# A change to a kernel

A Trainium2 kernel in raw Bass. Each change is traced through the code before it is run; then its result is given, and at the end why.

## The inputs

The reference program's inputs, by name, type and shape:

~~~text
L0_attn_resid: float32 [4, 1024, 256]
L0_attn_norm_w: float32 [256]
L0_attn_skip_w: float32 [512, 256]
L0_attn_in_w: float32 [512, 256]
L0_attn_conv_w: float32 [512, 4]
L0_attn_conv_b: float32 [512]
L0_attn_wd1: float32 [128, 512]
L0_attn_wd2: float32 [512, 128]
L0_attn_wd2_b: float32 [512]
L0_attn_wB: float32 [16, 512]
L0_attn_wC: float32 [16, 512]
L0_attn_A_log: float32 [512, 16]
L0_attn_W_D: float32 [512]
L0_attn_out_w: float32 [256, 512]
L0_ffn_Wr: float32 [256, 8]
L0_ffn_W1: float32 [8, 256, 512]
L0_ffn_V1: float32 [8, 256, 512]
L0_ffn_W2: float32 [8, 512, 256]
~~~

## The kernel

This version passes the check below. Parts that the changes do not touch are left out, as marked.

~~~python
import concourse.bass as bass
from concourse import mybir
from contextlib import ExitStack
F32 = mybir.dt.float32
I32 = mybir.dt.int32
ALU = mybir.AluOpType
ACT = mybir.ActivationFunctionType
AX = mybir.AxisListType
P = 128
BATCH, SEQ, D = 4, 1024, 256
E, N, R, TAPS = 512, 16, 128, 4
EXPERTS, FF, TOPK = 8, 512, 2
EPS = 1e-5
TOKENS = BATCH * SEQ
KD, KE = D // P, E // P
CH = 256
SUB = CH // P
CHUNKS = TOKENS // CH
CPB = SEQ // CH
TT = TOKENS // P
# ... lines 21 to 28 stand in the diff
B_PLACES = {
    0: [0, 0, 1, 2, 2, 4, 4, 8, 8, 10, 14, 17, 18, 18, 18, 25, 28, 30],
    1: [1, 2, 2, 2, 4, 4, 8, 10, 10, 10, 10, 10, 17, 17, 18, 24, 28, 29],
# ... lines 32 to 39 stand in the diff
    14: [3, 3, 3, 8, 16],
    15: [3, 6, 6, 9, 18],
    "other": [3, 3, 3, 15, 17],
# ... lines 43 to 53 stand in the diff
LAST_GATE = (25, 27)
DVE_CONV = (0, 2)
EXP_SLOTS, STATE_SLOTS, PART_SLOTS, ROW_PAIRS = 4, 4, 2, 4
# ... lines 57 to 66 stand in the diff
        for place, kind in zip(table.get(c, table["other"]), kinds):
            at[place].append((kind + (chunk,)) if len(kind) > 1 else (kind[0], 0, chunk))
    if c >= 1:
# ... lines 70 to 83 stand in the diff
    else:
        work = [("FA", JT), ("FC", JT), ("CP", 0), ("LL",), ("CP", 1)]
    assert len(work) == len(places)
    for place, piece in zip(places, work):
        at[place].append(piece)
# ... lines 89 to 92 left out
        for place, kind in zip(RA_PLACES, ("RA", "RC", "RD", "RP", "RB", "RE")):
            at[place].append((kind,))
    return at
def prologue():
# ... lines 97 to 99 left out
    return [("B1", 0, 0)] + b2 + convs + x2 + [("B3", 0, 0), ("B4", 0, 0), ("B4", 1, 0), ("SP", 0, 0), ("SP", 1, 0), ("DL", 0, 0), ("ST",)]
def unit(w):
    return w // (2 * N), w // N % 2, w % N
def carried(c):
    return c % CPB < CPB - 1
def carry_copies(w):
    return sum(carried(2 * k // (2 * N)) for k in range(w // 2 + 1)) if w >= 0 else 0
LATER = {
# ... lines 108 to 114 stand in the diff
    every = [place for c in range(CHUNKS) for place in pieces(c)]
    at = [[] for _ in every]
    for g, place in enumerate(every):
        for piece in place:
            at[min(g + LATER[engine].get(piece[0], 0), len(at) - 1)].append(piece)
    return at
# ... lines 121 to 123 left out
def banks_of(piece):
    kind = piece[0]
# ... lines 126 to 129 left out
    if kind == "FA":
        return (["H"] if piece[1] < JT else []) + (["G"] if piece[1] > 0 else [])
    if kind == "FB":
        return (["V"] if piece[1] >= 0 else []) + (["X"] if piece[1] + 1 < JT else [])
    if kind == "FC":
        return ["X"] if piece[1] > 0 else []
# ... lines 136 to 142 stand in the diff
    order = list(prologue())
    for c in range(CHUNKS):
        for place in pieces(c):
# ... lines 146 to 148 left out
    for piece in order:
# ... lines 150 to 154 left out
        for piece in place:
# ... lines 156 to 158 left out
def mamba_moe(nc, x, norm_w, skip_wT, in_wT, conv_w, conv_b, wd1T, wd2T, wd2_b, wBCT, A_log, W_D, out_wT,
              Wr, W1, V1, W2, ident, tri, cst, out):
    USES, ADDS = count_uses()
    ctx = ExitStack()
    with ctx:
        def sb(name, shape, dt=F32):
# ... lines 165 to 171 stand in the diff
        out_rows = out.rearrange("b l d -> (b l) d")
        w1 = sb("w1", [P, EXPERTS * WE])
        v1 = sb("v1", [P, EXPERTS * WE])
        w2 = sb("w2", [P, EXPERTS * WE])
        inw = sb("inw", [P, KD, E])
# ... lines 177 to 194 left out
        rstd = sb("rstd", [P, TT])
        nmr = sb("nmr", [P, TT])
# ... lines 197 to 208 stand in the diff
        xin = sb("xin", [P, KE, TAPS - 1 + CH])
        dg = sb("dg", [P, KE, P])
# ... lines 211 to 222 left out
        scr = sb("scr", [P, 4 * D + 3 * FF + KD * 2 * P])
        mst = sb("mst", [P, 2, D])
        cuts = [0]
        for size in (4 * D, FF, FF, FF, KD * 2 * P):
            cuts.append(cuts[-1] + size)
# ... lines 228 to 243 stand in the diff
        bank = {b: ctx.enter_context(nc.psum_tensor(f"bank{b}", [P, 512], F32)) for b in "HVXG"}
        ld_first = sem("ld_first")
        ld_small = sem("ld_small")
        ld_late = sem("ld_late")
# ... lines 248 to 257 stand in the diff
        sact = sem("sact")
        full = {b: sem("full_" + b) for b in "HVXG"}
        free = {b: sem("free_" + b) for b in "HVXG"}
# ... lines 261 to 272 left out
        dg_set = sem("dg_set")
        res_set = sem("res_set")
# ... lines 275 to 281 stand in the diff
        s_b = sem("s_b")
        s_a = sem("s_a")
# ... lines 284 to 286 left out
        s_sum = sem("s_sum")
        y_taken = sem("y_taken")
# ... lines 289 to 295 stand in the diff
        o_out = sem("o_out")
        block = ctx.enter_context(nc.Block())
        def at_least(eng, s, value):
            if value > 0:
                eng.wait_ge(s, value)
        def wait_full(eng, b, piece):
            at_least(eng, full[b], USES[b, piece] + 1)
        def wait_free(eng, b, piece):
            at_least(eng, free[b], USES[b, piece])
        def wait_taken(eng, b, piece):
            at_least(eng, free[b], USES[b, piece] + 1)
        def wait_added(eng, piece):
            at_least(eng, added, 16 * ADDS[piece])
        def wait_landed(eng, piece):
            at_least(eng, added, 16 * (ADDS[piece] + 1))
# ... lines 311 to 319 stand in the diff
            wait_full(eng, "H", ("O1", 0, c - 2))
            wait_full(eng, "V", ("O1", 0, c - 2))
        def add_delta(eng, ops, c):
            eng.wait_ge(spx, 6 * c + 6)
            wait_taken(eng, "V", ("B4", 1, c))
# ... lines 325 to 327 left out
        def _(sp):
            def load_quarter(t):
                sp.dma_start(xall[:, t:t + 8, :], x_rows[t * P:(t + 8) * P, :].rearrange("(t p) d -> p t d", p=P)).then_inc(ld_x[t // 8], 16)
            def load_chunk(c):
# ... lines 332 to 341 stand in the diff
                    sp.wait_ge(s_part, 2 * (k - ROW_PAIRS) + 2)
                if q == 0 and n == 0:
                    sp.wait_ge(brow_w, 32 * (c + 1))
                sp.dma_start(bcr[:, k % ROW_PAIRS * 2:k % ROW_PAIRS * 2 + 2, :],
                             brow_d[N * c + n:N * c + n + 2, :].unsqueeze(0).to_broadcast([P, 2, 2 * CH])).then_inc(ld_bc[k % ROW_PAIRS], 16)
            def do(piece):
# ... lines 348 to 358 left out
                elif kind == "O3":
                    s, c = piece[1], piece[2]
                    t = SUB * c + s
                    if c == CHUNKS - 1:
                        wait_taken(sp, "HV"[s], piece)
# ... lines 364 to 392 stand in the diff
                    wait_landed(sp, ("O3", 1, CHUNKS - 3 + piece[1]))
                    sp.dma_start(out_rows[t0 * P:t1 * P, :], acc[t0 * P:t1 * P, :]).then_inc(o_out, 16)
                elif kind == "LL":
                    wait_landed(sp, ("FC", JT))
                    wait_full(sp, "G", ("FA", JT))
# ... lines 398 to 419 left out
            at = places_of("SP")
# ... lines 421 to 429 left out
        def _(act):
# ... lines 431 to 461 left out
            def do(piece):
# ... lines 463 to 517 left out
                elif kind == "B4":
# ... lines 519 to 526 left out
                    for i in range(2):
                        e = 2 * q + i
                        nc.scalar.activation(y1[:, e, :], bank[b][:, i * CH:(i + 1) * CH], ACT.Abs,
                                             bias=db[:, e:e + 1]).then_inc(spx, 1)
                        ins = nc.scalar.activation(delta[:, c % 2, e, :], bank[b][:, i * CH:(i + 1) * CH], ACT.Relu,
                                                   bias=db[:, e:e + 1])
# ... lines 533 to 549 left out
                elif kind == "O3":
# ... lines 551 to 553 left out
                    if c < CHUNKS - 1:
                        wait_full(act, b, piece)
                        if c > 0:
                            wait_landed(act, ("O3", 1, c - 1))
                        nc.scalar.activation(mst[:, s, :], bank[b][:, 0:D], ACT.Copy).then_inc(free[b], 1)
                elif kind == "R":
                    i = piece[1]
# ... lines 561 to 566 stand in the diff
                    if 1 <= i <= TT // 2:
                        for k, t in enumerate((2 * i - 2, 2 * i - 1)):
                            wait_full(act, "HV"[k], piece)
                            at_least(act, lgt, t - 1)
                            nc.scalar.activation(xT[:, k, :, :], bank["HV"[k]][:, 0:D].rearrange("p (k t) -> p k t", k=KD),
                                                 ACT.Copy).then_inc(free["HV"[k]], 1)
# ... lines 573 to 592 stand in the diff
                        wait_full(act, "H", piece)
                        if j > 0:
                            wait_taken(act, "V", ("FB", j - 1))
                        nc.scalar.activation(th, bank["H"][:, :], ACT.Tanh, scale=0.5).then_inc(s_th, 1)
                    if j > 0:
                        wait_full(act, "G", piece)
                        if j > 1:
                            wait_full(act, "X", ("FC", j - 1))
                        nc.scalar.activation(gT, bank["G"][:, :], ACT.Copy).then_inc(free["G"], 1)
                elif kind == "FB":
# ... lines 603 to 621 stand in the diff
                    nc.scalar.activation(Am[:, :, :], Am[:, :, :], ACT.Exp).then_inc(aprep, 1)
                if piece == ("ST",):
# ... lines 624 to 629 left out
            at = places_of("ACT")
# ... lines 631 to 641 left out
                do(piece)
        @block.gpsimd
# ... lines 644 to 656 stand in the diff
                nc.gpsimd.tensor_scalar(dg[:, e, :], idn[:, :], WD[:, e:e + 1], None, ALU.mult).then_inc(dg_set, 1)
            pool.wait_ge(aprep, 1)
            nc.gpsimd.tensor_scalar(Am[:, :, :], Am[:, :, :], -1.0, 1.0, ALU.mult, ALU.mult).then_inc(wprep, 1)
            def parts(w):
                pool.wait_ge(s_scan, 2 * w + 2)
                at_least(pool, s_sum, w - PART_SLOTS + 1)
# ... lines 663 to 668 stand in the diff
                    i = piece[1]
                    if i == 0:
                        pool.wait_ge(stat, STAT_LN[1])
# ... lines 672 to 678 left out
                if kind == "CW" and piece[2] not in DVE_CONV:
# ... lines 680 to 682 left out
                    nc.gpsimd.tensor_tensor(x2[:, c % 2, e, :], x2[:, c % 2, e, :], tap[:, 0, :], ALU.add).then_inc(cvs, 1)
                    nc.gpsimd.tensor_tensor(tap[:, 1, :], tap[:, 1, :], tap[:, 2, :], ALU.add).then_inc(cvs, 1)
                    pool.wait_ge(cvs, 2 * k + 2)
# ... lines 686 to 707 stand in the diff
                    nc.gpsimd.indirect_dma_start(
                        out=acc, out_offset=bass.IndirectOffsetOnAxis(ap=idx[:, j:j + 1], axis=0),
                        in_=tok[:, 2 + j % 2, :], in_offset=None, compute_op=ALU.add).then_inc(added, 16)
                elif kind == "O3" and piece[1] == 1 and piece[2] < CHUNKS - 1:
# ... lines 712 to 721 left out
            at = places_of("POOL")
# ... lines 723 to 732 left out
        def _(pe):
            pe.wait_ge(ld_first, 16 * FIRST_LOADS)
            def sum_parts(w):
# ... lines 736 to 739 left out
                for s in range(SUB):
                    for i in range(2):
                        mm = pe.matmul(yps[:, s, i * P:(i + 1) * P], part[:, w % PART_SLOTS, i, s * P:(s + 1) * P], idn[:, :],
# ... lines 743 to 745 left out
            def do(piece):
                kind = piece[0]
                if kind == "B1":
                    c = piece[2]
                    wait_free(pe, "G", piece)
                    for s in range(SUB):
                        pe.wait_ge(z_done, SUB * c + s + 1)
                        for k in range(KD):
                            mm = pe.transpose(bank["G"][:, k * CH + s * P:k * CH + (s + 1) * P],
# ... lines 755 to 790 left out
                elif kind == "O1":
# ... lines 792 to 794 left out
                    for q, b in enumerate("HV"):
# ... lines 796 to 799 left out
                        for s in range(SUB):
                            for i in range(2):
                                e = 2 * q + i
                                mm = pe.matmul(bank[b][:, i * CH + s * P:i * CH + (s + 1) * P], yT[:, s, e * P:(e + 1) * P], idn[:, :],
                                               start=False, stop=(s == SUB - 1 and i == 1), is_transpose=True, skip_group_check=True)
                        mm.then_inc(full[b], 1)
                elif kind == "O3":
# ... lines 807 to 813 left out
                    for k in range(KE):
                        mm = pe.matmul(bank[b][:, 0:D], y1[:, k, s * P:(s + 1) * P], outw[:, k, :],
                                       start=(k == 0), stop=(k == KE - 1))
                    mm.then_inc(full[b], 1)
                elif kind == "R":
# ... lines 819 to 821 left out
                    if i >= 2:
                        for k, t in enumerate((2 * i - 4, 2 * i - 3)):
                            wait_taken(pe, "HV"[k], ("R", i - 1))
                            for kd in range(KD):
                                mm = pe.matmul(bank["X"][:, t * EXPERTS:(t + 1) * EXPERTS], xT[:, k, kd, :], wrt[:, kd, :],
                                               start=(kd == 0), stop=(kd == KD - 1))
                            mm.then_inc(lgt, 1)
                    if 1 <= i <= TT // 2:
                        for k, t in enumerate((2 * i - 2, 2 * i - 1)):
                            wait_free(pe, "HV"[k], piece)
                            pe.wait_ge(xn_r, t + 1)
                            for kd in range(KD):
                                mm = pe.transpose(bank["HV"[k]][:, kd * P:(kd + 1) * P], tok[:, t % 4, kd * P:(kd + 1) * P], idn[:, :])
                            mm.then_inc(full["HV"[k]], 1)
                elif kind == "RP":
                    pe.wait_ge(stat, STAT_MASK)
                    pe.wait_ge(ones_set, 1)
# ... lines 839 to 849 stand in the diff
                        wait_free(pe, "H", piece)
                        for k in range(KD):
                            mm = pe.matmul(bank["H"][:, :], xT[:, j % 2, k, :], w1[:, bass.ds(col + k * FF, FF)],
                                           start=(k == 0), stop=(k == KD - 1))
                        mm.then_inc(full["H"], 1)
                    if j > 0:
                        wait_free(pe, "G", piece)
                        wait_taken(pe, "V", ("FB", j - 1))
                        for k in range(FF // P):
                            mm = pe.transpose(bank["G"][:, k * P:(k + 1) * P], vs[:, k * P:(k + 1) * P], idn[:, :])
                        mm.then_inc(full["G"], 1)
                elif kind == "FB":
                    j = piece[1]
                    if j + 1 < JT:
                        if j < 0:
                            pe.wait_ge(lgt, TT)
                        pe.wait_ge(ld_xs[(j + 1) % 2], 16 * ((j + 1) // 2 + 1))
                        wait_free(pe, "X", piece)
                        for k in range(KD):
                            mm = pe.transpose(bank["X"][:, k * P:(k + 1) * P], tok[:, (j + 1) % 2, k * P:(k + 1) * P], idn[:, :])
# ... lines 870 to 875 stand in the diff
                        mm.then_inc(full["V"], 1)
                elif kind == "FC" and piece[1] > 0:
# ... lines 878 to 883 stand in the diff
                    mm.then_inc(full["X"], 1)
            columns = {}
            for piece in prologue():
                do(piece)
            at = places_of("PE")
# ... lines 889 to 898 left out
        def _(dve):
            done = [0]
            def link(ins):
                done[0] += 1
                ins.then_inc(stat, 1)
                dve.wait_ge(stat, done[0])
# ... lines 905 to 959 left out
            def scan(w, i):
# ... lines 961 to 967 left out
                dve.wait_ge(s_a, 2 * w + i + 1)
                first = 0.0 if c % CPB == 0 else carry[:, q, n, i:i + 1]
# ... lines 970 to 976 stand in the diff
                dve.wait_ge(lgt, TT)
                link(v.tensor_copy(lg, bank["X"][:, 0:TT * EXPERTS].rearrange("p (t e) -> p t e", t=TT)))
                link(v.tensor_reduce(m1, lg, AX.X, ALU.max))
                link(v.tensor_tensor(lg, lg, wide(m1), ALU.subtract))
# ... lines 981 to 986 left out
            def router_pick(src, m, oh):
# ... lines 988 to 993 left out
                link(v.tensor_tensor(oh, cand, wide(id1), ALU.is_equal))
            def router_others():
                link(v.scalar_tensor_tensor(out=gt2.rearrange("p t e -> p (t e)"), in0=oh1.rearrange("p t e -> p (t e)"), scalar=2.0,
                                            in1=gt.rearrange("p t e -> p (t e)"), op0=ALU.mult, op1=ALU.add))
# ... lines 998 to 1010 stand in the diff
                wait_full(dve, "V", ("RP",))
                v.tensor_copy(tot, bank["V"][:, 0:TT * EXPERTS].rearrange("p (t e) -> p t e", t=TT)).then_inc(free["V"], 1)
                wait_taken(dve, "V", ("RP",))
                dve.wait_ge(ones_set, 1)
# ... lines 1015 to 1023 left out
                link(v.tensor_tensor(inc, inc, tot, ALU.subtract))
                v.tensor_tensor(slot, inc, bank["H"][:, 0:TT * EXPERTS].rearrange("p (t e) -> p t e", t=TT), ALU.add).then_inc(free["H"], 1)
                wait_taken(dve, "H", ("RP",))
            def router_slots():
# ... lines 1028 to 1046 stand in the diff
                    e, c = piece[1], piece[2]
                    first = 3 * (KE * len([k for k in DVE_CONV if k < c]) + e)
                    if kind == "CV":
                        wait_taken(dve, "G" if e < 2 else "V", ("B2", e // 2, c))
# ... lines 1051 to 1079 left out
                elif kind == "RD":
                    router_pick(gt2, m2, oh2)
                    router_scores()
                elif kind == "RB":
# ... lines 1084 to 1089 stand in the diff
                    v.scalar_tensor_tensor(out=th, in0=th, scalar=1.0, in1=bank["H"][:, :],
                                           op0=ALU.add, op1=ALU.mult).then_inc(free["H"], 1)
                elif kind == "FB" and piece[1] >= 0:
                    j = piece[1]
# ... lines 1094 to 1100 stand in the diff
                    wait_full(dve, "HV"[s], piece)
                    dve.wait_ge(ld_last, 16)
                    wait_landed(dve, ("O3", 1, CHUNKS - 2))
                    v.tensor_tensor(mst[:, s, :], bank["HV"[s]][:, 0:D], last[:, s, :], ALU.add).then_inc(free["HV"[s]], 1)
# ... lines 1105 to 1109 left out
            at = places_of("DVE")
# ... lines 1111 to 1123 left out
def kernel(L0_attn_resid, L0_attn_norm_w, L0_attn_skip_w, L0_attn_in_w, L0_attn_conv_w, L0_attn_conv_b, L0_attn_wd1,
# ... lines 1125 to 1133 left out
    arrays = {
# ... lines 1135 to 1140 left out
        "cst": np.tile(table, (P, 1)),
# ... lines 1142 to 1149 left out
~~~

## The check

Each version is built for the chip and then run in the instruction-level simulator with its race detector on. The run must end, and the outputs must be finite and agree with the reference within bounds. A version can fail by a data race, a semaphore race, a deadlock, NaN or inf, wrong values, a read of memory that it has not written, or a refusal by the build. The simulator fills memory that was never written with NaN and refuses most reads of bytes that still belong to an earlier tile.

## Change 1, to the kernel above

~~~diff
--- before.py
+++ after.py
@@ -21,8 +21,7 @@
 JT = TOKENS * TOPK // P + EXPERTS
 GROUPS = ((0, SUB), (SUB, TT))
 STAT_VAR, STAT_RMS, STAT_LN = (1, 19), (9, 27), (18, 36)
-STAT_LOGITS, STAT_MASK, STAT_END = 39, 58, 76
-SLOTS = JT * P
+STAT_LOGITS, STAT_MASK, STAT_END = 39, 58, 82
 WE = KD * FF
 assert WE == (FF // P) * D
 B_PIECES = [("B1",), ("B2", 0), ("CV", 0), ("CW", 0), ("B2", 1), ("CV", 1), ("CW", 1), ("CV", 2), ("CW", 2), ("CV", 3), ("CW", 3), ("X2",), ("B3",), ("B4", 0), ("B4", 1), ("SP", 0), ("SP", 1), ("DL",)]
@@ -32,8 +31,8 @@
     14: [3, 5, 6, 8, 8, 11, 12, 14, 14, 15, 15, 18, 21, 22, 22, 22, 28, 28],
     "other": [3, 6, 9, 9, 9, 11, 12, 14, 14, 16, 16, 18, 20, 22, 24, 24, 27, 29],
 }
-DISPATCH = {1: 5, 2: 6, 3: 5}
-FFN_TILES = {c: 7 if c < 10 else 6 for c in range(4, 15)}
+FFN_TILES = {c: {2: 4, 3: 5, 4: 5, 5: 5, 14: 5}.get(c, 6) for c in range(2, 15)}
+ROUNDS, ROUND = 8, TOPK * TT // 8
 O_PIECES = [("O2", 0), ("O2", 1), ("O1",), ("O3", 0), ("O3", 1)]
 O_PLACES = {
     1: [1, 1, 1, 7, 16],
@@ -43,11 +42,10 @@
 }
 F_PLACES = {
     0: [0, 2, 3, 7, 10, 13, 16, 16, 17, 17, 21, 21, 22, 22, 25, 27, 28, 30],
-    1: [2, 8, 14, 20, 26],
-    2: [2, 7, 12, 17, 22, 27],
-    3: [1, 6, 11, 17, 22, 29],
+    1: [2, 5, 7, 10, 12, 15, 17, 20, 23, 26],
+    2: [8, 10, 12, 14, 16, 18, 21, 23, 25, 27, 29, 31],
+    "five": [0, 2, 4, 6, 9, 11, 13, 15, 17, 19, 21, 24, 26, 28, 30],
     "six": [0, 0, 4, 7, 9, 11, 12, 12, 15, 16, 18, 23, 26, 26, 28, 29, 30, 31],
-    "seven": [0, 0, 3, 4, 7, 9, 11, 12, 12, 13, 15, 16, 18, 20, 23, 26, 26, 28, 29, 30, 31],
     15: [6, 17, 26, 26, 31],
 }
 RA_PLACES = [29, 29, 29, 30, 30, 30]
@@ -57,10 +55,8 @@
 UNITS = CHUNKS * 2 * N
 EXP_AHEAD, PART_LAG, SUM_LAG = 2, 1, 2
 DVE_DELTA = (2,)
-RING = 5
-ROW = D + 2
 FIRST_FFN, LAST_FFN = min(FFN_TILES), max(FFN_TILES)
-assert sum(FFN_TILES.values()) == JT and sum(DISPATCH.values()) == TT // 2
+assert sum(FFN_TILES.values()) == JT
 def pieces(c):
     at = [[] for _ in range(2 * N)]
     def put(table, kinds, chunk):
@@ -70,14 +66,11 @@
         put(O_PLACES, O_PIECES, c - 1)
     if c + 1 < CHUNKS:
         put(B_PLACES, B_PIECES, c + 1)
-    places = F_PLACES[c if c in F_PLACES else {6: "six", 7: "seven"}[FFN_TILES[c]]]
+    places = F_PLACES[c if c in F_PLACES else {5: "five", 6: "six"}[FFN_TILES[c]]]
     if c == 0:
         work = [("R", i) for i in range(TT // 2 + 2)]
-    elif c in DISPATCH:
-        first = sum(DISPATCH[k] for k in DISPATCH if k < c)
-        work = [("D", first + i) for i in range(DISPATCH[c])]
-        if first + DISPATCH[c] == TT // 2:
-            work.append(("FB", -1))
+    elif c == 1:
+        work = [("M", r) for r in range(ROUNDS)] + [("MF",), ("FB", -1)]
     elif c <= LAST_FFN:
         first = sum(FFN_TILES[k] for k in FFN_TILES if k < c)
         work = [(kind, first + k) for k in range(FFN_TILES[c]) for kind in ("FA", "FB", "FC")]
@@ -108,7 +101,7 @@
     "PE": {"B5": 5},
     "ACT": {"FC": 1, "B5": 6, "B4": 1, "SP": 1, "B3": 1},
     "DVE": {"FA": 1, "FB": 1, "X2": 5},
-    "POOL": {"FC": 3, "O3": 5, "CW": 1, "O2": 3, "RES": 5, "D": 1, "CV": 5, "O1": 3, "U": 5, "R": 2},
+    "POOL": {"FC": 3, "O3": 5, "CW": 1, "O2": 3, "RES": 5, "CV": 5, "O1": 3, "U": 5, "R": 2},
     "SP": {"B3": 1, "D": 2, "B1": 5, "R": 2, "FC": 1},
 }
 def places_of(engine):
@@ -136,7 +129,7 @@
     if kind == "R":
         return ["H", "V"] if 1 <= piece[1] <= TT // 2 else []
     return {"B1": ["G"], "B3": ["G"], "O1": ["H", "V"],
-            "RP": ["H", "V"]}.get(kind, [])
+            "RP": ["H", "V"], "MF": ["X"]}.get(kind, [])
 def adds(piece):
     return (piece[0] == "FC" and piece[1] > 0) or (piece[0] == "O3" and piece[1] == 1 and piece[2] < CHUNKS - 1)
 def count_uses():
@@ -165,7 +158,7 @@
             return ctx.enter_context(nc.sbuf_tensor(name, shape, dt))
         def sem(name):
             return ctx.enter_context(nc.semaphore(name))
-        xbuf = nc.dram_tensor("xbuf", (SLOTS, ROW), F32, kind="Internal").ap()
+        xt = nc.dram_tensor("xt", (TOKENS + P, D), F32, kind="Internal").ap()
         acc = nc.dram_tensor("acc", (TOKENS + P, D), F32, kind="Internal").ap()
         brow_d = nc.dram_tensor("brows", (CHUNKS * N, 2 * CH), F32, kind="Internal").ap()
         x_rows = x.rearrange("b l d -> (b l) d")
@@ -197,12 +190,11 @@
         s2 = sb("s2", [P, TT])
         nm2 = sb("nm2", [P, TT])
         r1 = sb("r1", [P, TT])
-        wid = sb("wid", [P, TT, TOPK, 2])
         ids = sb("ids", [P, TT + 1], I32)
-        meta = sb("meta", [P, JT, 2])
+        idb = sb("idb", [P, TT + 1])
+        meta = sb("meta", [P, JT])
         idx = sb("idx", [P, JT], I32)
-        sl1 = sb("sl1", [P, TT], I32)
-        sl2 = sb("sl2", [P, TT], I32)
+        whole = sb("whole", [P, TOPK * TT], I32)
         te = sb("te", [1, JT], I32)
         xch = sb("xch", [P, 2, SUB, D])
         rnT = sb("rnT", [P, 2, KD, CH])
@@ -228,16 +220,22 @@
         tok, th, vs, gT, xT = (scr[:, i:j] for i, j in zip(cuts, cuts[1:]))
         tok = tok.rearrange("p (i d) -> p i d", d=D)
         xT = xT.rearrange("p (i k t) -> p i k t", i=2, k=KD)
-        ring = [scr[:, k * TOPK * ROW:(k + 1) * TOPK * ROW].rearrange("p (i d) -> p i d", d=ROW) for k in range(RING)]
         resid = [th.rearrange("p (i d) -> p i d", d=D), vs.rearrange("p (i d) -> p i d", d=D)]
         last = th.rearrange("p (i d) -> p i d", d=D)
-        empty = gT[:, 0:ROW]
+        empty = gT[:, 0:D]
         brow = tap[0:2 * N, 0, :]
         xall = w1[:, :].rearrange("p (t d) -> p t d", t=TT)
-        rt = v1[:, :].rearrange("p (k t e) -> p k t e", k=WE * EXPERTS // (TT * EXPERTS), t=TT)
         trim = w2[:, 0:P]
         ones = w2[:, P:2 * P]
         csts = w2[:, 2 * P:2 * P + cst.shape[1]]
+        rt = w2[:, 3 * TT * EXPERTS:14 * TT * EXPERTS].rearrange("p (k t e) -> p k t e", t=TT, e=EXPERTS)
+        maps = w2[:, 14 * TT * EXPERTS:]
+        hot = [maps[:, k * ROUND * P:(k + 1) * ROUND * P].rearrange("p (t q) -> p t q", t=ROUND) for k in range(2)]
+        vals = [maps[:, 2 * ROUND * P + k * ROUND * 2 * JT:2 * ROUND * P + (k + 1) * ROUND * 2 * JT].rearrange("p (t q) -> p t q", t=ROUND)
+                for k in range(2)]
+        steps = w2[:, 5 * P:6 * P]
+        assert 2 * P + cst.shape[1] <= 5 * P and 6 * P <= 3 * TT * EXPERTS
+        score, lane, tile, back = (rt[:, 9].rearrange("p t e -> p (t e)")[:, k * TOPK * TT:(k + 1) * TOPK * TT] for k in range(4))
         ups = ctx.enter_context(nc.psum_tensor("ups", [P, 2, CH], F32))
         bps = [ctx.enter_context(nc.psum_tensor(f"bps{i}", [P, 2, CH], F32)) for i in range(2)]
         yps = ctx.enter_context(nc.psum_tensor("yps", [P, SUB, 2 * P], F32))
@@ -248,10 +246,13 @@
         ld_x = [sem(f"ld_x{i}") for i in range(4)]
         bst = sem("bst")
         ones_set = sem("ones_set")
-        ld_w = sem("ld_w")
+        ld_w1 = sem("ld_w1")
+        ld_v1 = sem("ld_v1")
+        ld_w2 = sem("ld_w2")
         ld_xch = [sem("ld_xch0"), sem("ld_xch1")]
         zero_set = sem("zero_set")
-        zeroed = sem("zeroed")
+        xt_zero = sem("xt_zero")
+        xt_out = [sem("xt_out0"), sem("xt_out1")]
         wprep = sem("wprep")
         aprep = sem("aprep")
         stat = sem("stat")
@@ -275,7 +276,9 @@
         res_out = [sem("res_out0"), sem("res_out1")]
         id_set = sem("id_set")
         added = sem("added")
-        ld_meta = sem("ld_meta")
+        hot_set = sem("hot_set")
+        val_set = sem("val_set")
+        placed = sem("placed")
         idx_set = sem("idx_set")
         brow_w = sem("brow_w")
         ld_bc = [sem(f"ld_bc{i}") for i in range(ROW_PAIRS)]
@@ -289,7 +292,6 @@
         xn_r = sem("xn_r")
         xTr = sem("xTr")
         lgt = sem("lgt")
-        disp = [sem(f"disp{i}") for i in range(RING)]
         ld_xs = [sem("ld_xs0"), sem("ld_xs1")]
         s_th = sem("s_th")
         ld_last = sem("ld_last")
@@ -311,9 +313,10 @@
         def wait_residual(eng):
             for i in range(2):
                 eng.wait_ge(res_out[i], 16 * TT // 4)
-        def wait_dispatched(eng):
-            for i in range(RING):
-                eng.wait_ge(disp[i], 32 * len(range(i, TT, RING)))
+        def wait_rows(eng):
+            eng.wait_ge(xt_zero, 16)
+            for i in range(2):
+                eng.wait_ge(xt_out[i], 16 * TT // 4)
         def wait_x2_read(eng, c):
             wait_full(eng, "G", ("B3", 0, c - 2))
             eng.wait_ge(xps, 2 * (c - 1))
@@ -332,10 +335,6 @@
                 if c >= 2:
                     wait_full(sp, "G", ("B1", 0, c - 2))
                 sp.dma_start(xch[:, c % 2, :, :], x_rows[c * CH:(c + 1) * CH, :].rearrange("(s p) d -> p s d", p=P)).then_inc(ld_xch[c % 2], 16)
-            def load_tile(j):
-                if j >= 2:
-                    wait_full(sp, "X", ("FB", j - 3))
-                sp.dma_start(tok[:, j % 2, :], xbuf[j * P:(j + 1) * P, 0:D]).then_inc(ld_xs[j % 2], 16)
             def load_rows(k):
                 c, q, n = unit(2 * k)
                 if k >= ROW_PAIRS:
@@ -364,29 +363,23 @@
                         sp.dma_start(out_rows[t * P:(t + 1) * P, :], mst[:, s, :]).then_inc(o_out, 16)
                 elif kind == "R" and piece[1] < TT // 2:
                     i = piece[1]
-                    if i < 8:
-                        sp.wait_ge(id_set, 3)
-                        a0, a1 = i * JT // 8, (i + 1) * JT // 8
-                        sp.dma_start(xbuf.rearrange("(a p) d -> p a d", p=P)[:, a0:a1, :],
-                                     empty.unsqueeze(1).to_broadcast([P, a1 - a0, ROW])).then_inc(zeroed, 16)
+                    if i == 0:
+                        sp.wait_ge(zero_set, 1)
+                        sp.dma_start(xt[TOKENS:TOKENS + P, :], empty).then_inc(xt_zero, 16)
+                    sp.wait_ge(xn_r, 2 * (i + 1))
+                    sp.dma_start(xt[2 * i * P:2 * (i + 1) * P, :].rearrange("(s p) d -> p s d", p=P),
+                                 tok[:, 2 * i % 4:2 * i % 4 + 2, :]).then_inc(xt_out[i % 2], 16)
                     sp.wait_ge(res_set, 2 * (i + 1))
                     sp.dma_start(acc[2 * i * P:2 * (i + 1) * P, :].rearrange("(s p) d -> p s d", p=P),
                                  resid[i % 2]).then_inc(res_out[i % 2], 16)
-                elif kind == "D" and piece[1] == TT // 2 - 1:
-                    sp.wait_ge(xn_r, 2 * TT)
+                elif kind == "R" and piece[1] == TT // 2:
+                    sp.dma_start(v1[:, :].rearrange("p (e k f) -> p e k f", e=EXPERTS, k=KD), V1.rearrange("e (k p) f -> p e k f", p=P)).then_inc(ld_v1, 16)
+                    sp.wait_ge(xn_r, TT)
                     sp.wait_ge(res_set, TT)
-                    sp.dma_start(w1[:, :].rearrange("p (e k f) -> p e k f", e=EXPERTS, k=KD), W1.rearrange("e (k p) f -> p e k f", p=P)).then_inc(ld_w, 16)
-                elif kind == "RE":
-                    sp.wait_ge(stat, STAT_END)
-                    sp.dma_start(v1[:, :].rearrange("p (e k f) -> p e k f", e=EXPERTS, k=KD), V1.rearrange("e (k p) f -> p e k f", p=P)).then_inc(ld_w, 16)
-                    sp.dma_start(w2[:, :].rearrange("p (e k f) -> p e k f", e=EXPERTS, k=FF // P), W2.rearrange("e (k p) f -> p e k f", p=P)).then_inc(ld_w, 16)
-                elif kind == "FB" and piece[1] == -1:
-                    wait_dispatched(sp)
-                    load_tile(0)
-                    load_tile(1)
-                    sp.dma_start(meta[:, :, :], xbuf.rearrange("(a p) d -> p a d", p=P)[:, :, D:ROW]).then_inc(ld_meta, 16)
-                elif kind == "FA" and piece[1] + 2 < JT:
-                    load_tile(piece[1] + 2)
+                    sp.dma_start(w1[:, :].rearrange("p (e k f) -> p e k f", e=EXPERTS, k=KD), W1.rearrange("e (k p) f -> p e k f", p=P)).then_inc(ld_w1, 16)
+                elif kind == "MF":
+                    wait_taken(sp, "X", piece)
+                    sp.dma_start(w2[:, :].rearrange("p (e k f) -> p e k f", e=EXPERTS, k=FF // P), W2.rearrange("e (k p) f -> p e k f", p=P)).then_inc(ld_w2, 16)
                 elif kind == "CP":
                     t0, t1 = ((0, TT - 2 * SUB), (TT - 2 * SUB, TT - SUB))[piece[1]]
                     wait_landed(sp, ("FC", JT))
@@ -561,6 +554,7 @@
                     if i < TT // 2:
                         if i >= 2:
                             wait_full(act, "V", ("R", i - 1))
+                            act.wait_ge(xt_out[i % 2], 16 * (i // 2))
                         for t in (2 * i, 2 * i + 1):
                             nc.scalar.activation(tok[:, t % 4, :], xall[:, t, :], ACT.Identity, bias=nmr[:, t:t + 1],
                                                  scale=rstd[:, t:t + 1]).then_inc(xn_r, 1)
@@ -573,20 +567,6 @@
                 elif kind == "RA":
                     act.wait_ge(stat, STAT_LOGITS)
                     nc.scalar.activation(rt[:, 1], rt[:, 0], ACT.Exp).then_inc(sact, 1)
-                elif kind == "D":
-                    for t in (2 * piece[1], 2 * piece[1] + 1):
-                        if t == 0:
-                            wait_full(act, "V", ("R", TT // 2))
-                            act.wait_ge(lgt, TT)
-                            act.wait_ge(zeroed, 16 * 8)
-                            wait_residual(act)
-                            act.wait_ge(stat, STAT_MASK)
-                            act.wait_ge(id_set, 5)
-                        if t >= RING:
-                            act.wait_ge(disp[t % RING], 32 * (t // RING))
-                        nc.scalar.activation(ring[t % RING][:, :, 0:D], xall[:, t, :].unsqueeze(1).to_broadcast([P, TOPK, D]),
-                                             ACT.Identity, bias=nmr[:, t:t + 1], scale=rstd[:, t:t + 1])
-                        nc.scalar.activation(ring[t % RING][:, :, D:ROW], wid[:, t, :, :], ACT.Copy).then_inc(xn_r, 1)
                 elif kind == "FA":
                     j = piece[1]
                     if j < JT:
@@ -603,19 +583,18 @@
                     j = piece[1]
                     if j + 1 < JT:
                         wait_full(act, "X", piece)
-                        if j < 0:
-                            wait_dispatched(act)
                         nc.scalar.activation(xT[:, (j + 1) % 2, :, :], bank["X"][:, 0:D].rearrange("p (k t) -> p k t", k=KD),
                                              ACT.Copy).then_inc(free["X"], 1)
                 elif kind == "FC" and piece[1] > 0:
                     j = piece[1] - 1
                     wait_full(act, "X", piece)
                     if j == 0:
-                        act.wait_ge(ld_meta, 16)
+                        act.wait_ge(idx_set, 2)
+                        wait_rows(act)
                     if j >= 2:
                         wait_landed(act, ("FC", j - 1))
                     nc.scalar.activation(tok[:, 2 + j % 2, :], bank["X"][:, 0:D], ACT.Identity,
-                                         scale=meta[:, j, 0:1]).then_inc(free["X"], 1)
+                                         scale=meta[:, j:j + 1]).then_inc(free["X"], 1)
             for piece in prologue():
                 if piece == ("X2", 0, 0):
                     act.wait_ge(ld_small, 16 * SMALL_LOADS)
@@ -644,13 +623,10 @@
         def _(pool):
             nc.gpsimd.memset(empty, 0.0).then_inc(zero_set, 1)
             nc.gpsimd.memset(edge[:, :, :], 0.0).then_inc(zero_set, 1)
-            nc.gpsimd.iota(ids[:, 0:TT], [[P, TT]], base=0, channel_multiplier=1).then_inc(id_set, 1)
+            nc.gpsimd.iota(ids[:, 0:TT], [[P, TT]], base=-TOKENS, channel_multiplier=1).then_inc(id_set, 1)
             nc.gpsimd.iota(ids[:, TT:TT + 1], [[P, 1]], base=TOKENS, channel_multiplier=1).then_inc(id_set, 1)
             pool.wait_ge(id_set, 2)
-            pool.wait_ge(zero_set, 1)
-            nc.gpsimd.tensor_copy(empty[:, D + 1:D + 2], ids[:, TT:TT + 1]).then_inc(id_set, 1)
-            nc.gpsimd.tensor_copy(wid[:, :, 0, 1], ids[:, 0:TT]).then_inc(id_set, 1)
-            nc.gpsimd.tensor_copy(wid[:, :, 1, 1], ids[:, 0:TT]).then_inc(id_set, 1)
+            nc.gpsimd.tensor_copy(idb[:, :], ids[:, :]).then_inc(id_set, 1)
             pool.wait_ge(ld_first, 16 * FIRST_LOADS)
             pool.wait_ge(ld_small, 16 * SMALL_LOADS)
             for e in range(KE):
@@ -663,6 +639,11 @@
                 nc.gpsimd.tensor_tensor(part[:, w % PART_SLOTS, :, :], hb[:, w % STATE_SLOTS, :, :],
                                         bcr[:, w % (2 * ROW_PAIRS), CH:2 * CH].unsqueeze(1).to_broadcast([P, 2, CH]),
                                         ALU.mult).then_inc(s_part, 1)
+            def gather(j):
+                if j >= 2:
+                    wait_full(pool, "X", ("FB", j - 3))
+                nc.gpsimd.indirect_dma_start(out=tok[:, j % 2, :], out_offset=None, in_=xt,
+                                             in_offset=bass.IndirectOffsetOnAxis(ap=idx[:, j:j + 1], axis=0)).then_inc(ld_xs[j % 2], 16)
             def do(piece):
                 kind = piece[0]
                 if kind == "R" and piece[1] < TT // 2:
@@ -686,22 +667,24 @@
                     nc.gpsimd.tensor_tensor(x2[:, c % 2, e, :], x2[:, c % 2, e, :], tap[:, 1, :], ALU.add).then_inc(conv, 1)
                 elif kind == "DL" and piece[2] not in DVE_DELTA:
                     add_delta(pool, nc.gpsimd, piece[2])
-                elif kind == "D":
-                    if piece[1] == 0:
-                        pool.wait_ge(zeroed, 16 * 8)
-                        pool.wait_ge(stat, STAT_END)
-                    for t in (2 * piece[1], 2 * piece[1] + 1):
-                        pool.wait_ge(xn_r, TT + t + 1)
-                        for k, sl in enumerate((sl1, sl2)):
-                            nc.gpsimd.indirect_dma_start(
-                                out=xbuf, out_offset=bass.IndirectOffsetOnAxis(ap=sl[:, t:t + 1], axis=0),
-                                in_=ring[t % RING][:, k, :], in_offset=None).then_inc(disp[t % RING], 16)
+                elif kind == "M":
+                    r = piece[1]
+                    at = slice(r * ROUND, (r + 1) * ROUND)
+                    which, whose = vals[r % 2][:, :, JT:2 * JT], vals[r % 2][:, :, 0:JT]
+                    pool.wait_ge(val_set, 3 * r + 1)
+                    nc.gpsimd.tensor_tensor(whose, which, back[:, at].unsqueeze(2).to_broadcast([P, ROUND, JT]), ALU.mult).then_inc(val_set, 1)
+                    pool.wait_ge(val_set, 3 * r + 2)
+                    nc.gpsimd.tensor_tensor(which, which, score[:, at].unsqueeze(2).to_broadcast([P, ROUND, JT]), ALU.mult).then_inc(val_set, 1)
+                elif kind == "FB" and piece[1] == -1:
+                    pool.wait_ge(idx_set, 2)
+                    wait_rows(pool)
+                    gather(0)
+                    gather(1)
+                elif kind == "FA" and piece[1] + 2 < JT:
+                    gather(piece[1] + 2)
                 elif kind == "FC" and piece[1] > 0:
                     j = piece[1] - 1
                     if j == 0:
-                        pool.wait_ge(ld_meta, 16)
-                        nc.gpsimd.tensor_copy(idx[:, :], meta[:, :, 1]).then_inc(idx_set, 1)
-                        pool.wait_ge(idx_set, 1)
                         wait_residual(pool)
                     wait_taken(pool, "X", piece)
                     wait_added(pool, piece)
@@ -839,11 +822,19 @@
                     for b, w in (("H", trim), ("V", ones)):
                         wait_free(pe, b, piece)
                         pe.matmul(bank[b][:, 0:TT * EXPERTS], w, rt[:, 7].rearrange("p t e -> p (t e)"), start=True, stop=True).then_inc(full[b], 1)
+                elif kind == "M":
+                    r = piece[1]
+                    pe.wait_ge(hot_set, r + 1)
+                    pe.wait_ge(val_set, 3 * r + 3)
+                    for k in range(ROUND):
+                        mm = pe.matmul(bank["X"][:, 0:2 * JT], hot[r % 2][:, k, :], vals[r % 2][:, k, :],
+                                       start=(r == 0 and k == 0), stop=(r == ROUNDS - 1 and k == ROUND - 1))
+                    mm.then_inc(placed if r < ROUNDS - 1 else full["X"], 1)
                 elif kind == "FA":
                     j = piece[1]
                     if j < JT:
                         if j == 0:
-                            pe.wait_ge(ld_w, 48)
+                            pe.wait_ge(ld_w1, 16)
                         col = pe.value_load(te[0:1, j:j + 1], min_val=0, max_val=(EXPERTS - 1) * WE)
                         columns[j] = col
                         wait_taken(pe, "X", ("FB", j - 1))
@@ -870,6 +861,8 @@
                         mm.then_inc(full["X"], 1)
                     if j >= 0:
                         wait_free(pe, "V", piece)
+                        if j == 0:
+                            pe.wait_ge(ld_v1, 16)
                         for k in range(KD):
                             mm = pe.matmul(bank["V"][:, :], xT[:, j % 2, k, :], v1[:, bass.ds(columns[j] + k * FF, FF)],
                                            start=(k == 0), stop=(k == KD - 1))
@@ -878,6 +871,8 @@
                     j = piece[1] - 1
                     wait_taken(pe, "G", ("FA", j + 1))
                     wait_free(pe, "X", piece)
+                    if j == 0:
+                        pe.wait_ge(ld_w2, 16)
                     for k in range(FF // P):
                         mm = pe.matmul(bank["X"][:, 0:D], gT[:, k * P:(k + 1) * P], w2[:, bass.ds(columns[j] + k * D, D)],
                                        start=(k == 0), stop=(k == FF // P - 1))
@@ -970,7 +965,9 @@
                 v.tensor_tensor_scan(hb[:, w % STATE_SLOTS, i, :], aexp[:, w % EXP_SLOTS, i, :], bps[w % 2][:, i, :],
                                      first, ALU.mult, ALU.add).then_inc(s_scan, 1)
             lg, gt, eq, cand, oh1, gt2, oh2, msk = (rt[:, k] for k in range(8))
-            m1, m2, id1, den = (rt[:, 8 + k].rearrange("p t e -> p (t e)")[:, 0:TT] for k in range(4))
+            m1, m2, id1, den, nt, end, off = (rt[:, 8].rearrange("p t e -> p (t e)")[:, k * TT:(k + 1) * TT] for k in range(7))
+            nt, end, off = (a[:, 0:EXPERTS] for a in (nt, end, off))
+            spot, ratio, rest, under0 = (rt[:, 10].rearrange("p t e -> p (t e)")[:, k * TOPK * TT:(k + 1) * TOPK * TT] for k in range(4))
             def wide(a):
                 return a.unsqueeze(2).to_broadcast([P, TT, EXPERTS])
             def router_logits():
@@ -998,13 +995,11 @@
             def router_scores():
                 link(v.tensor_tensor(den, m1, m2, ALU.add))
                 link(v.reciprocal(den, den))
-                link(v.scalar_tensor_tensor(out=wid[:, :, 0, 0], in0=m1, scalar=0.5, in1=den, op0=ALU.mult, op1=ALU.mult))
-                link(v.scalar_tensor_tensor(out=wid[:, :, 1, 0], in0=m2, scalar=0.5, in1=den, op0=ALU.mult, op1=ALU.mult))
+                link(v.scalar_tensor_tensor(out=score[:, 0:TT], in0=m1, scalar=0.5, in1=den, op0=ALU.mult, op1=ALU.mult))
+                link(v.scalar_tensor_tensor(out=score[:, TT:2 * TT], in0=m2, scalar=0.5, in1=den, op0=ALU.mult, op1=ALU.mult))
                 link(v.tensor_tensor(msk, oh1, oh2, ALU.add))
                 assert done[0] == STAT_MASK, done
             slot, tot, inc, tmp = rt[:, 0], rt[:, 1], rt[:, 2], rt[:, 3]
-            nt, end, off = (rt[:, 12 + k].rearrange("p t e -> p (t e)")[:, 0:EXPERTS] for k in range(3))
-            f1, f2 = (rt[:, 15 + k].rearrange("p t e -> p (t e)")[:, 0:TT] for k in range(2))
             def router_counts():
                 steps128 = csts[:, TT * EXPERTS:TT * EXPERTS + TT]
                 wait_full(dve, "H", ("RP",))
@@ -1028,19 +1023,39 @@
                 tiles = csts[:, TT * EXPERTS + TT:TT * EXPERTS + TT + JT]
                 link(v.tensor_scalar(off, off, float(P), None, ALU.mult))
                 link(v.tensor_tensor(slot, slot, off.unsqueeze(1).to_broadcast([P, TT, EXPERTS]), ALU.add))
-                for oh, f, sl in ((oh1, f1, sl1), (oh2, f2, sl2)):
+                for k, oh in enumerate((oh1, oh2)):
                     link(v.tensor_tensor(tmp, oh, slot, ALU.mult))
-                    link(v.tensor_reduce(f, tmp, AX.X, ALU.add))
-                    link(v.tensor_copy(sl[:, :], f))
+                    link(v.tensor_reduce(spot[:, k * TT:(k + 1) * TT], tmp, AX.X, ALU.add))
+                link(v.tensor_scalar(ratio, spot, 1.0 / P, None, ALU.mult))
+                link(v.tensor_copy(whole[:, :], ratio))
+                link(v.tensor_copy(ratio, whole[:, :]))
+                link(v.scalar_tensor_tensor(out=rest, in0=ratio, scalar=-float(P), in1=spot, op0=ALU.mult, op1=ALU.add))
+                link(v.tensor_scalar(under0, rest, 0.0, None, ALU.is_lt))
+                link(v.tensor_tensor(tile, ratio, under0, ALU.subtract))
+                link(v.scalar_tensor_tensor(out=lane, in0=under0, scalar=float(P), in1=rest, op0=ALU.mult, op1=ALU.add))
+                dve.wait_ge(id_set, 3)
+                link(v.tensor_tensor(back.rearrange("p (k t) -> p k t", k=TOPK), idb[:, 0:TT].unsqueeze(1).to_broadcast([P, TOPK, TT]),
+                                     lane.rearrange("p (k t) -> p k t", k=TOPK), ALU.subtract))
                 k = JT * EXPERTS
-                big = v1[0:1, 20 * TT * EXPERTS:20 * TT * EXPERTS + k].rearrange("p (j e) -> p j e", e=EXPERTS)
-                fl = v1[0:1, 24 * TT * EXPERTS:24 * TT * EXPERTS + JT]
+                big = maps[0:1, 0:k].rearrange("p (j e) -> p j e", e=EXPERTS)
+                fl = maps[0:1, k:k + JT]
                 link(v.tensor_tensor(big, tiles[0:1, :].unsqueeze(2).to_broadcast([1, JT, EXPERTS]),
                                      end[0:1, :].unsqueeze(1).to_broadcast([1, JT, EXPERTS]), ALU.is_ge))
                 link(v.tensor_reduce(fl, big, AX.X, ALU.add))
                 link(v.tensor_scalar(fl, fl, float(EXPERTS - 1), float(WE), ALU.min, ALU.mult))
                 link(v.tensor_copy(te[:, :], fl))
                 assert done[0] == STAT_END, done
+            def value_rows(r):
+                if r >= 2:
+                    dve.wait_ge(placed, r - 1)
+                at = slice(r * ROUND, (r + 1) * ROUND)
+                tiles = csts[:, TT * EXPERTS + TT:TT * EXPERTS + TT + JT].unsqueeze(1).to_broadcast([P, ROUND, JT])
+                at_least(dve, val_set, 3 * r)
+                v.tensor_tensor(vals[r % 2][:, :, JT:2 * JT], tiles, tile[:, at].unsqueeze(2).to_broadcast([P, ROUND, JT]), ALU.is_equal).then_inc(val_set, 1)
+                if r == 0:
+                    dve.wait_ge(ones_set, 2)
+                v.tensor_tensor(hot[r % 2], steps.unsqueeze(1).to_broadcast([P, ROUND, P]),
+                                lane[:, at].unsqueeze(2).to_broadcast([P, ROUND, P]), ALU.is_equal).then_inc(hot_set, 1)
             def do(piece):
                 kind = piece[0]
                 if kind in ("CV", "CW") and piece[2] in DVE_CONV:
@@ -1084,6 +1099,16 @@
                     router_counts()
                 elif kind == "RE":
                     router_slots()
+                    v.tensor_tensor_scan(steps, ones, ones, -1.0, ALU.mult, ALU.add).then_inc(ones_set, 1)
+                elif kind == "M":
+                    value_rows(piece[1])
+                elif kind == "MF":
+                    wait_full(dve, "X", piece)
+                    v.tensor_copy(meta[:, :], bank["X"][:, JT:2 * JT]).then_inc(idx_set, 1)
+                    where = rt[:, 0].rearrange("p t e -> p (t e)")[:, 0:JT]
+                    v.tensor_scalar(where, bank["X"][:, 0:JT], idb[:, TT:TT + 1], 0.25, ALU.add, ALU.add).then_inc(free["X"], 1)
+                    wait_taken(dve, "X", piece)
+                    v.tensor_copy(idx[:, :], where).then_inc(idx_set, 1)
                 elif kind == "FA" and piece[1] < JT:
                     j = piece[1]
                     dve.wait_ge(s_th, j + 1)
@@ -1094,7 +1119,7 @@
                     wait_full(dve, "V", piece)
                     wait_taken(dve, "H", ("FA", j))
                     if j == 0:
-                        wait_dispatched(dve)
+                        wait_residual(dve)
                     v.tensor_tensor(vs, th, bank["V"][:, :], ALU.mult).then_inc(free["V"], 1)
                 elif kind == "O3" and piece[2] == CHUNKS - 1:
                     s = piece[1]
~~~

### Trace

1. The hunks in order.
- Constants: STAT_END 82; rounds ROUNDS = 8, ROUND = 64/8 = 8; new FFN_TILES and F_PLACES; pieces M and MF replace D in chunk 1. LATER drops POOL "D".
- banks_of gains MF on bank X.
- DRAM `xt` replaces `xbuf`. `wid`, `sl1`, `sl2` go; `idb` and `whole` come; `meta` shrinks.
- `rt`, `maps`, `hot`, `vals`, `steps` now lie in w2.
- Semaphores: ld_w splits in three; xt_zero, xt_out, hot_set, val_set, placed are new; zeroed, disp, ld_meta go.
- SP: `xt` stores, V1 and W1 loads in R, W2 load in MF.
- ACT: xt_out wait in R; D and its waits removed; FC 1 waits on idx_set and rows.
- POOL: iota base, `idb`, products in M, gathers.
- PE: M matmuls into X; split weight waits.
- DVE: slots arithmetic, value_rows, MF, wait_residual in FB 0.

2. Piece counts. JT = 4096·2/128 + 8 = 72. FFN_TILES gives 4 + 5·3 + 6·8 + 5 = 72. Lists: chunk 1 has 8+1+1 = 10 places, chunk 2 has 12 = 4·3, "five" has 15. The asserts hold.

3. Column layout of w2 (8·1024 = 8192 columns). trim 0–128, ones 128–256, csts 256–616 (256+32+72 read), steps 640–768, rt 768–3584 (11 blocks of 256), maps from 3584 with 4608 columns. hot takes 2·1024, vals 2·1152, in all 4352. Nothing overlaps, except that `big` and `fl` (648 columns of maps) lie under hot[0]; both are DVE and linked before value_rows(0). Closed.

4. STAT_END. Six linked instructions become 4 in the loop plus ratio, whole, ratio, rest, under0, tile, lane, back: 12, so 76 + 6 = 82. The assert agrees.

5. Values. `back` is token − 4096 − lane. A slot (j, q) sums one such term; adding `idb[:, TT:TT+1]` = 4096 + q gives the token, and an empty slot gives 4096 + q, the zeroed rows of `xt`. The 0.25 falls the same way for truncation and rounding. The scan of ones from −1.0 gives 0, 1, …, 127 in `steps`. The meaning is right.

6. The rounds. Does vals[r % 2] get overwritten early? r = 0: DVE raises val_set to 1, POOL to 2 and 3; PE waits on 3 and hot_set 1. r = 2: DVE waits `placed` ≥ 1 and val_set ≥ 6, so round 0's matmuls have finished. r = 7: placed ≥ 6, and the last matmul signals `full["X"]`. Each val_set increment follows a wait for the previous value, so no other increment can stand in for it. X accumulates 144 columns with start only at r = 0, k = 0; the logits in X were read by linked DVE steps before hot_set 1. Closed.

7. X accounting. MF has USES 0, so DVE waits full ≥ 1 and raises free to 1. FB −1 on PE then waits free ≥ 1. These balance.

8. `tok` reuse. ACT at R 2 refills slots 0 and 1 after `wait_full(act, "V", ("R", i - 1))` and `xt_out[0]` ≥ 16, which is the store of piece 0. At i = 15, xt_out[1] ≥ 112, that is seven stores. Gathers later wait `wait_rows`, which covers both the stores and the zero rows. Closed.

9. The W2 load. Previously it waited for STAT_END, and the routing scratch lay in v1. Now SP does `wait_taken(sp, "X", piece)`, which is free["X"] ≥ 1, and then stores W2 over `w2[:, :]`, all 8192 columns. Who still uses w2 then? In MF, DVE sets `where = rt[:, 0]...[:, 0:JT]`, which is w2 columns 768 to 840. The `tensor_scalar` that writes `where` is the instruction that carries `.then_inc(free["X"], 1)`. After it, DVE runs `wait_taken(dve, "X", piece)` and `v.tensor_copy(idx[:, :], where)`, which reads columns 768 to 840.

10. Is that read ordered before the DMA? The increment that releases SP is the same one that releases the DVE copy. The copy signals idx_set to 2, and SP never waits on idx_set in the printed MF lines. SP has no other wait here, since the load follows the one wait directly. The DMA goes to DVE's source bytes through separate ports, and nothing on DVE's queue holds SP's queue. So the read of `where` and the W2 write are unordered. Other users of w2 are finished: PE's matmuls before full["X"], POOL's products before those. The one open read is `where`.

11. Would timing save it? A DMA issued from SP takes about 0.6 µs to its first byte by the Trainium skill's DMA page, so the copy would usually read first. That is no ordering, and a race detector asks for ordering. The finding stands.

12. Removed waits of ACT's D piece. `wait_residual(act)` went with it. `resid[0]` is `th`, and SP's residual DMA of i = 14 reads it. ACT's FA 0 writes `th` after `wait_full(act, "H", piece)` only. PE's FA 0 waits ld_w1 and the X copy; SP's W1 load waits res_set, which marks the residual computed, not stored. wait_rows waits xt_out, not res_out. DVE waits wait_residual only at FB 0, after `th` has been written, and POOL only at FC 1. No printed wait of ACT or PE on res_out stands before ACT's write, so this looks like a possible second race, in chunk 2. Part of the RES code is left out, so it ranks behind step 10.

13. Remaining places. `empty` is in gT, first rewritten in FA 1, which follows the gathers and so xt_zero. `xall` under the W1 load is guarded by xn_r TT and res_set TT. V1 no longer shares with the router. PE's waits on ld_v1 and ld_w2 precede first use. POOL touches SBUF only in its new products; DVE's new reads of PSUM take one PSUM tensor each. No refusal or cycle appears: DVE, POOL and PE chain forward in each round.

14. Weighing. Values, counts and the handshakes of the rounds hold. The unordered pair in MF, DVE's read of `where` in w2 against the W2 load, is present on every schedule and comes in chunk 1; the `th` pair would follow in chunk 2. The forecast is a data race.

Verdict before the run: it fails with a data race (chance of passing: 4 in 100).

### Result

The version failed with a data race.

~~~text
RaceCondition: Single-core race (core 0)
READ(w2) without proper synchronization with prior op WRITE(w2) that updates ld_w2 to 16, but this READ only waited on ld_w2 >= 0. The prior op is SDMA packets on HWDGE queue of SP (qSPDynamicHW) engines 0,1,2,3,4,5,6,7,8,9,10,11,12,13,14,15 (#94 on engine 0).
Prior Instruction I-215 :  SP DMACopy wait:S[free_X]>=1 out=[dt.float32@w2_set:[[8192, 128], [256, 32], [1, 256]]] in=[dt.float32@in_W2_set:[[256, 128], [32768, 32], [1, 256]]] queue=qSPDynamicHW mode=Copy oob_is_err=True cce_op=AluOpType.bypass single_packet=False ant_dge_precooked=True  update:S[ld_w2]+=16
Current Instruction I-17201 : DVE TensorCopy wait:S[free_X]>=1 out=[dt.int32@idx_set:[[72, 128], [1, 72]]] in=[dt.float32@w2_set+768:[[8192, 128], [1, 72]]]  update:S[idx_set]++1
~~~

## Trying a fix

Steps 9 and 10 found this: I-215 is SP's W2 load after free_X 1, and I-17201 is the copy into `idx` reading `where` at w2+768. SP must wait for that copy, idx_set 2. Step 12's unordered `th` pair is the same slip; ACT gets `wait_residual` there.

~~~diff
--- before.py
+++ after.py
@@ -379,5 +379,5 @@
                     sp.dma_start(w1[:, :].rearrange("p (e k f) -> p e k f", e=EXPERTS, k=KD), W1.rearrange("e (k p) f -> p e k f", p=P)).then_inc(ld_w1, 16)
                 elif kind == "MF":
-                    wait_taken(sp, "X", piece)
+                    sp.wait_ge(idx_set, 2)
                     sp.dma_start(w2[:, :].rearrange("p (e k f) -> p e k f", e=EXPERTS, k=FF // P), W2.rearrange("e (k p) f -> p e k f", p=P)).then_inc(ld_w2, 16)
                 elif kind == "CP":
@@ -572,4 +572,6 @@
                     if j < JT:
                         wait_full(act, "H", piece)
+                        if j == 0:
+                            wait_residual(act)
                         if j > 0:
                             wait_taken(act, "V", ("FB", j - 1))
~~~

idx_set reaches 2 only when the copy from `where` is done, and that copy follows free_X, so the W2 load comes after every router use of w2. ACT's first write of `th` now follows all residual stores, 128 per semaphore, issued in R pieces. Neither wait closes a cycle. What remains is a hidden race where the removed D waits had ordered left-out code, such as the first O3 addition to `acc`. Chance of passing: 80 in 100.

The patched version passed the check.

The run confirms that with both waits in place the check finds no race; it was not run on a chip. `sp.wait_ge(idx_set, 2)` cures the fault and gives up only the overlap of the W2 load with the copy.

ACT's `wait_residual(act)` is not proven: no run tested it alone. "Step 12's unordered `th` pair is the same slip" is a guess at left-out lines. Even if the pair were unordered, a dropped wait would be another slip than an increment that comes before the last read. The wait likely repeats an order that already stands.

## Why change 1 failed

The deciding rule, from the code and the message: a semaphore increment carried by a compute instruction covers that engine's compute up to it, not a later read on that queue.

Before the change the routing scratch lay in v1, `idx` was filled from `meta`, and the W2 load waited for STAT_END.

The chip lacks this order as well; were the DMA to land first, `idx` would hold converted W2 values. The copy likely reads first. Chip outcome not run.

The trace in hindsight. Steps 9 and 10 decided it. The layout (768, 3584, 4352), STAT_END 82, seven stores at i = 15 and `placed` at 6 for r = 7 recount correctly.

Step 14 goes too far where it says "the `th` pair would follow in chunk 2". The failing run stopped at the w2 pair, and the patched version has a wait there, so neither run shows such a race. Step 12's doubt rests on left-out lines: "POOL only at FC 1" skips POOL's O3 body, which is not printed and likely waits for the residual stores before adding into `acc`. In POOL's order that piece comes at place 16 + 5 = 21 of chunk 1, before `gather(0)` at 26, and FA 0 follows that gather through ld_xs.

To carry over. When scratch moves into a buffer that a later DMA refills, check that the DMA is ordered after the last use of the scratch, directly or through a chain of waits. An increment carried by the instruction that writes the scratch does not cover a read that follows it.
